# A change to a kernel

A Trainium2 kernel in raw Bass. Each change is traced through the code before it is run; then its result is given, and at the end why.

## The inputs

The reference program's inputs, by name, type and shape:

~~~text
x: float32 [6250, 256]
src: int32 [100000]
dst: int32 [100000]
L0_gnn_W1: float32 [6, 256, 256]
L0_gnn_b1: float32 [6, 256]
L0_gnn_g1: float32 [6, 256]
L0_gnn_be1: float32 [6, 256]
L0_gnn_W2: float32 [6, 256, 256]
L0_gnn_b2: float32 [6, 256]
L0_gnn_g2: float32 [6, 256]
L0_gnn_be2: float32 [6, 256]
L0_mix_kln_weight: float32 [8, 1, 32]
L0_mix_kln_bias: float32 [8, 1, 32]
L0_mix_vln_weight: float32 [8, 1, 32]
L0_mix_vln_bias: float32 [8, 1, 32]
L0_ffn_Wr: float32 [256, 8]
L0_ffn_br: float32 [8]
L0_ffn_W1: float32 [8, 256, 256]
L0_ffn_b1: float32 [8, 256]
L0_ffn_g1: float32 [8, 256]
L0_ffn_be1: float32 [8, 256]
L0_ffn_m1: float32 [8, 256]
L0_ffn_v1: float32 [8, 256]
L0_ffn_W2: float32 [8, 256, 256]
L0_ffn_b2: float32 [8, 256]
L0_ffn_g2: float32 [8, 256]
L0_ffn_be2: float32 [8, 256]
L0_ffn_m2: float32 [8, 256]
L0_ffn_v2: float32 [8, 256]
L0_ffn_Wo: float32 [8, 256, 256]
L0_ffn_bo: float32 [8, 256]
~~~

## The kernel

This version passes the check below. Parts that the changes do not touch are left out, as marked.

~~~python
import concourse.bass as bass
from concourse import mybir
from contextlib import ExitStack
P = 128
LANES = 16
def gps_layer(nc, N, E, x, src, dst, dst_next, base, gnn_w1, gnn_w2, gnn_par, mix_par, ffn_w, ffn_par, ffn_wr, ffn_br,
              ffn_bo, out):
    fp32, i32 = mybir.dt.float32, mybir.dt.int32
    bf16, i16, u8, f32r = mybir.dt.bfloat16, mybir.dt.int16, mybir.dt.uint8, mybir.dt.float32r
    ALU, ACT, AX = mybir.AluOpType, mybir.ActivationFunctionType, mybir.AxisListType
    D = gnn_w1.shape[3]
    FB = D // P
    L = gnn_w1.shape[0]
# ... lines 14 to 29 left out
    S = NC
    ST = ET // S
    GJ = 4
    QS = [0, 3, 6, 9]
# ... lines 34 to 40 left out
    N1 = S * G1
    GPS = len(QS)
    NGR = S * GPS
# ... lines 44 to 46 left out
    BP, BU = AT // BJ - 1, len(BUILDS)
    NBLD = S * BU
    BR = 3
    HB = [(0, 17), (17, 33), (33, 49)]
    BC = len(HB)
# ... lines 52 to 54 left out
    NBLK0 = NC * DU0
    QD = [0, 3, 6, 9, 12]
    N0 = N1 + (S - DU0) * GD
    NGR0 = NGR + (S - DU0) * len(QD)
    HALF0, MIX0, MIX_LAG = 2, 3, 3
    SETS = [(c, t0, t1) for c in range(NC) for t0, t1 in ((0, TA), (TA, CT))]
    CA = 4
    NAC = 3
    NL = 3
    PRE, NDG, W1G, W2A = 6, 74, 75, 3
# ... lines 65 to 70 left out
    assert all((b - a) * BW <= 512 for a, b in HB) and W1G > NDG and W1G + 2 * NC - 4 >= (S - 1) * G1 + QS[1] + 2
    assert W1G + 2 * NC - 2 < N1 and HN >= P
# ... lines 73 to 83 left out
    with ctx:
# ... lines 85 to 92 left out
        LD_AT = AC_AT + (NAC - 1) * AC_BYTES
# ... lines 94 to 112 left out
        assert 2 * QUAD_BYTES + AC_BYTES <= RB_AT and NT * UW <= RB_AT and len(Ac) == NAC
# ... lines 114 to 125 left out
        off_f, off_bad = temp(NBLD), temp(NBLD)
# ... lines 127 to 129 left out
        wide = temp(BR * BJ * NT * BW, bf16, 2).rearrange("p (i j n) -> p i j n", i=BR, j=BJ)
        assert place[0] <= YC_AT + YC_BYTES
        place[0] = YC_AT + YC_BYTES
        srcoh = temp(BR * BJ * P, bf16, 2).rearrange("p (i j n) -> p i j n", i=BR, j=BJ)
# ... lines 134 to 178 left out
        off_i = sb("off_i", [P, NBLD], i32)
        step_i = sb("step_i", [P, NBLD], i32)
# ... lines 181 to 189 left out
        par = sb("par", [P, L, 6, FB])
# ... lines 191 to 240 left out
        s_oh, s_gh, s_gl, s_mmq, s_ev, s_gt, s_add = (sem(f"s_{n}") for n in ("oh", "gh", "gl", "mmq", "ev", "gt", "add"))
        s_sh, s_sl, s_ac, s_dn, s_dad = (sem(f"s_{n}") for n in ("sh", "sl", "ac", "dn", "dad"))
        s_am, s_doh, s_dmm, s_aev = (sem(f"s_{n}") for n in ("am", "doh", "dmm", "aev"))
# ... lines 244 to 246 left out
        s_par, s_z1, s_z1e, s_bst, s_bn, s_bnsq, s_bnr, s_a1, s_z2, s_z2e = (
# ... lines 248 to 265 left out
        HALVES = 2 * NC
        W1_PARTS = HALVES + 1
        LAST_PART = (NC - 1) * CN + 2 * P
        LAND_USES = [(NBLK - k + NL - 1) // NL for k in range(NL)]
        LAND_USES0 = [(NBLK0 - k + NL - 1) // NL for k in range(NL)]
        def first_layer(l):
            return isinstance(l, int) and l == 0
        def units(l):
            return DU0 if first_layer(l) else S
        def quads(l):
            return N0 if first_layer(l) else N1
        def quads_before(l):
            return 0 if first_layer(l) else l * N1 + N0 - N1
        def groups_before(l):
            return 0 if first_layer(l) else l * NGR + NGR0 - NGR
        def blocks_before(l):
            return 0 if first_layer(l) else l * NBLK + NBLK0 - NBLK
        def tile_of(n):
            if n >= N1:
                u, q = divmod(n - N1, GD)
                return (DU0 + u) * ST + GS + q * GJ
            return n // G1 * ST + n % G1 * GJ
        def tiles(n):
            q, end, total = (n % G1, G1, GS) if n < N1 else ((n - N1) % GD, GD, AT)
# ... lines 290 to 292 left out
        SLOT_TILES = [sum(tiles(n) for n in range(q, N1, RQ)) for q in range(RQ)]
        GROUPS = [(u * G1 + a, u * G1 + b - 1) for u in range(S) for a, b in zip(QS, QS[1:] + [G1])]
        GROUPS += [(N1 + u * GD + a, N1 + u * GD + b - 1) for u in range(S - DU0) for a, b in zip(QD, QD[1:] + [GD])]
        GROUP_OF = [g for g, (a, b) in enumerate(GROUPS) for _ in range(a, b + 1)]
        def ends_group(n):
            return GROUP_OF[n] if 0 <= n < N0 and GROUPS[GROUP_OF[n]][1] == n else None
        CHUNKS = [4, 5, 6, 0, 1, 2, 3]
        def row_buffer(pos):
            return CHUNKS[pos % NRB] % NRB
# ... lines 302 to 305 left out
        def loaded(l, pos):
            i = row_buffer(pos)
            first = [p for p in range(NC) if row_buffer(p) == i]
            if first_layer(l):
                return (first.index(pos) + 1) * LANES
            later = [p for p in first if p >= NRB]
            return (len(first) + (l - 1) * len(later) + later.index(pos) + 1) * LANES
# ... lines 313 to 319 left out
        def halves_before(l):
            return range(0, 0 if first_layer(l) else PRE)
        def halves_at(l, n):
            if first_layer(l):
                j, m = n - N1 - HALF0, N0 - N1 - HALF0
                return range(j * 2 * NBLK0 // m, (j + 1) * 2 * NBLK0 // m) if j >= 0 else range(0)
            m = 2 * NBLK - PRE
            return range(PRE + min(n, NDG) * m // NDG, PRE + min(n + 1, NDG) * m // NDG)
        def set_at(n, lag):
            last = N0 - 1 - MIX_LAG - N1
            starts = [N1 + MIX0 + i * (last - MIX0) // (len(SETS) - 1) for i in range(len(SETS))]
            return starts.index(n - lag) if n - lag in starts else None
        def build_tiles(B):
            t, n = BUILDS[B % BU]
            return B // BU * AT + t, n
        def builds_at(n):
            return range(min(n, N1 - 1) * NBLD // (N1 - 1), min(n + 1, N1 - 1) * NBLD // (N1 - 1))
        def half_cols(c, h):
# ... lines 338 to 348 stand in the diff
            return bank[4 + g % 2]
        def build_bank(B, c):
            return bank[((0, 1, 6), (2, 3, 7))[B % 2][c]]
        PRODUCTS = ("p1", "p2", "p6", "p7", "p5", "p3", "p4")
        ACT_PARTS = ("p1", "c11", "c22", "c12", "c21")
        SUMS = ("c11", "v", "w", "c22", "u", "c12", "c21")
        READ_BY = {"p2": "c11", "p6": "v", "p7": "w", "p5": "u", "p3": "c12", "p4": "c21"}
        NSH = len(biased)
        FV0, FA0, FB0 = len(SUMS), CT, NSH
        def product(n, second, name):
            return (2 * n + second) * len(PRODUCTS) + PRODUCTS.index(name) + 1
        def product_bank(e, second, name):
            return bank[((2 * e + second) * len(PRODUCTS) + PRODUCTS.index(name)) % 4]
        def act_part(n, second, name):
            return (2 * n + second) * len(ACT_PARTS) + ACT_PARTS.index(name) + 1
        def summed(n, second, name):
            return (2 * n + second) * len(SUMS) + SUMS.index(name) + 1 + FV0
# ... lines 366 to 372 left out
        def _(sp):
# ... lines 374 to 394 left out
            def load_rows(l, pos):
                c = CHUNKS[pos]
                if pos >= NRB:
                    hold(sp, s_sl, l * NC + pos - NRB + 1)
                    if first_layer(l):
                        hold(sp, s_mv, (pos - NRB + 1) * 2 * N_MV)
                if not first_layer(l):
                    hold(sp, s_yd[c % NRB], stored(l, c + (NC - 1 - c) // NRB * NRB))
                sp.dma_start(Rb[row_buffer(pos)], y_t[:, c * CT:(c + 1) * CT, :]).then_inc(s_rl[row_buffer(pos)], LANES)
            def load_block(l, k):
                if k >= NL:
                    hold(sp, s_ac, 2 * blocks_before(l) + 2 * (k - NL) + 2)
                elif not first_layer(l):
                    hold(sp, s_ac, 2 * blocks_before(l))
                sp.dma_start(Land[k % NL].rearrange("p t w -> p (t w)"), adjacency[k % units(l), CHUNKS[k // units(l)]]
                             ).then_inc(s_ap[k % NL], LANES)
            def dense_loads(l):
                u = units(l)
                for k in range(NL, NC * u):
                    if k % u == (u + 2) // 2 and NRB <= k // u + 2 < NC:
                        load_rows(l, k // u + 2)
                    load_block(l, k)
            def stray_indices(l):
                if first_layer(l):
                    sp.wait_ge(s_flag, 1)
                strays = sp.value_load(flag[0:1, 0:1], min_val=0, max_val=ET * P)
                with sp.If(strays):
                    with sp.Fori(0, LG) as g:
# ... lines 423 to 429 stand in the diff
            for c in range(NC):
                if c + 2 < NC:
                    sp.wait_ge(s_xn, (c + 1) * CT)
                    sp.dma_start(xin[c % 2], x_t[:, (c + 2) * CT:(c + 3) * CT, :]).then_inc(s_x[c + 2], LANES)
                sp.wait_ge(s_zx, 2 * (c + 1))
                sp.dma_start(xn_cols[:, :, c * CN:(c + 1) * CN], Zt[:, :, c * CN:(c + 1) * CN]).then_inc(s_xt, LANES)
            sp.wait_ge(s_map, 4)
            sp.dma_start(src_rows, idx[:, :]).then_inc(s_sr, LANES)
            sp.wait_ge(s_sr, LANES)
            stray_indices(0)
            for i in range(2):
                sp.wait_ge(s_xs[i], (NC + 1 - i) // 2 * LANES)
            sp.wait_ge(s_fl[1], S // 2 * LANES)
            for pos in range(NRB):
                load_rows(0, pos)
# ... lines 445 to 452 left out
                for k in range(NL):
                    load_block(l, k)
                for c in range(NC):
                    store_rows(l, c)
                stray_indices(l)
                dense_loads(l)
            with sp.Fori(1, L - 1) as l:
                layer(l)
                load_weights(l)
            with sp.Fori(L - 1, L) as l:
                layer(l)
# ... lines 464 to 470 stand in the diff
                if c >= 2:
                    sp.wait_ge(s_ftr, (c - 1) * CT)
                sp.dma_start(mixin[c % 2], xn_cols[:, :, c * CN:(c + 1) * CN]).then_inc(s_mixin[c % 2], LANES)
                if c == 1:
                    for k in range(3):
                        for e in range(X):
                            sp.dma_start(We[:, k, e, :, :], ffn_w[k, e]).then_inc(s_wf, LANES)
            sp.wait_ge(s_logit, NC)
            sp.dma_start(bo_b, ffn_bo.partition_broadcast(P)).then_inc(s_bo, LANES)
            with sp.Fori(0, NC - 1) as c:
                sp.wait_ge(s_fa, FA0 + (c + 1) * X * CT)
# ... lines 482 to 490 left out
        def _(pool):
# ... lines 492 to 540 left out
            def gather(l, n):
                rows, s_rows, _ = gathered(l, n)
                turn = RQ0 if first_layer(l) else RQ
                if n >= turn:
                    hold(pool, s_mmq, quads_before(l) + n - turn + 1)
# ... lines 546 to 585 left out
            with pool.Fori(1, L) as l:
# ... lines 587 to 639 left out
        def _(pe):
# ... lines 641 to 654 left out
            def rows_of_h(l):
                for c in range(NC):
                    for m in range(YP):
                        parts = len(FIRST_ROWS) - 1
                        if c == 0 and 2 * m in FIRST_ROWS:
                            pe.wait_ge(s_h, (l - 1) * (NC - 1 + parts) + FIRST_ROWS.index(2 * m) + 1)
                        elif c > 0 and m == 0:
# ... lines 662 to 670 left out
            def quad(l, n):
                g, q = GROUP_OF[n], n % 2
                first, last_ = (n == e for e in GROUPS[g])
                pe.wait_ge(s_oh, quads_before(l) + n + 1)
                if first and g >= 2:
                    pe.wait_ge(s_add, groups_before(l) + g - 1)
                rows, s_rows, there = gathered(l, n)
                if first_layer(l):
                    pe.wait_ge(s_rows, there)
                else:
                    pe.wait_ge(s_gl, (l - 1) * N1 + n + 1)
                for j in range(tiles(n)):
                    start, stop = first and j == 0, last_ and j == tiles(n) - 1
                    if first_layer(l):
                        last = mm(group_bank(g)[:, 0:D], onehot[:, q, j, :].bitcast(fp32), rows[:, j, :],
                                  start=start, stop=stop)
                    else:
                        last = mm(group_bank(g)[:, 0:2 * D], onehot[:, q, j, :],
                                  Gsp[n % RQ][:, j, :, :].rearrange("p k f -> p (k f)"), start=start, stop=stop)
                last.then_inc(s_mmq, 1)
            def group_columns(l, g):
# ... lines 692 to 698 stand in the diff
                    with pe.Fori(0, LG) as g:
                        for j in range(EJ):
                            hold(pe, s_stray[j], (l * LG + g + 1) * LANES)
                        with pe.Fori(0, NT) as w:
                            n = (l * LG + g) * NT + w
                            pe.wait_ge(s_loh, n + 1)
                            for j in range(EJ):
                                last = mm(bank[7][:, 0:D], onehotL[:, j, :], stray_rows(l)[:, j, :],
                                          start=(j == 0), stop=(j == EJ - 1))
                            last.then_inc(s_lmm, 1)
                            pe.wait_ge(s_lev, n + 1)
                            for b in range(FB):
# ... lines 711 to 713 left out
            def build_adjacency(B):
                u, q, i = B // BU, B % BU, B % BR
                d = pe.value_load(step_i[0:1, B:B + 1], min_val=0, max_val=BW - 1) if q else None
                for c, (h0, h1) in enumerate(HB):
                    dest = build_bank(B, c)[:, 0:(h1 - h0) * BW]
                    if B >= 2:
                        pe.wait_ge(s_aev, (B - 2) * BC + c + 1)
                    t, n = build_tiles(B)
                    for j in range(n):
                        if c == 0:
                            pe.wait_ge(s_doh, 2 * (t + j + 1))
                        last = mm(dest, srcoh[:, i, j, :], wide[:, i, j, h0 * BW:h1 * BW],
                                  start=(j == 0), stop=(j == n - 1 and (n > 1 or not q)))
                        if q and j == 0:
                            k, e = (B - 1) % BR, build_tiles(B - 1)[1] - 1
                            first = mm(dest.rearrange("p (h w) -> p h w", w=BW)[:, :, 0], srcoh[:, k, e, :],
# ... lines 730 to 736 stand in the diff
                    pe.wait_ge(s_aev, NBLD * BC)
                    pe.wait_ge(s_mone, 2)
                c, t0, t1 = SETS[i]
                for t in range(t1 - t0):
                    for b in range(FB):
                        last = mm(bank[6 + b][:, 0:P + 1], mxc[i % 2][:, t, 1 + b * P:1 + (b + 1) * P],
                                  mxc[i % 2][:, t, b * (P + 1):(b + 1) * (P + 1)], start=(i == 0 and t == 0),
                                  stop=(i == len(SETS) - 1 and t == t1 - t0 - 1))
                last.then_inc(s_kv, 1)
            def mix_totals():
                pe.wait_ge(s_kvc, 5)
# ... lines 748 to 755 left out
            def dense_half(l, x_):
                k, h = x_ // 2, x_ % 2
                pos = k // units(l)
                if h == 0:
                    if k % units(l) == 0:
                        pe.wait_ge(s_sl, l * NC + pos + 1)
                    if k >= 2:
                        pe.wait_ge(s_dad, (blocks_before(l) + k - 1) * FB)
                pe.wait_ge(s_ac, 2 * blocks_before(l) + x_ + 1)
                for i in range(CA) if h == 0 else range(CA, CT):
                    for s in range(2):
# ... lines 767 to 773 stand in the diff
                if first_layer(l):
                    if i == 0:
                        pe.wait_ge(s_add, NGR0)
                elif i == W1_PARTS - 1:
                    pe.wait_ge(s_add, groups_before(l) + NGR)
                elif i == W1_PARTS - 2:
                    pe.wait_ge(s_add, groups_before(l) + NGR - 1)
                elif x_ == HALVES - 1:
                    pe.wait_ge(s_add, groups_before(l) + (S - 1) * GPS)
                elif h == 0:
                    pe.wait_ge(s_add, groups_before(l) + (c + 1) * GPS + 1)
                if i == 0:
                    pe.wait_ge(s_dad, blocks_before(l + 1) * FB)
                    hold(pe, s_w1, (l + 1) * LANES)
                if i >= 2:
                    last = max(k for k in range(i) if W1_ORDER[k][3] == h)
                    pe.wait_ge(s_z1e, l * W1_PARTS + last + 1)
                for fo in range(FB):
# ... lines 792 to 815 stand in the diff
                    if first_layer(l) and i == 1:
                        mix_totals()
            def w2_stage(l):
                hold(pe, s_w2, (l + 1) * LANES)
                for c in range(NC):
                    for h in range(2):
                        if c > 0 and h == 0 or c == 0 and h == 1:
                            pe.wait_ge(s_a1, l * (NC + 2) + c + FB + h + (c > 0))
                        n0, n1 = half_cols(c, h)
                        if c > 0:
                            pe.wait_ge(s_z2e, l * HALVES + 2 * c + h - 1)
                        for fo in range(FB):
                            for b in range(FB):
                                if c == h == fo == 0:
                                    pe.wait_ge(s_a1, l * (NC + 2) + b + 1)
                                last = mm(bank[2 * h + fo][:, 0:HN], W2[:, b, fo * P:(fo + 1) * P],
                                          Zt[:, b, n0:n1], start=(b == 0), stop=(b == FB - 1))
# ... lines 833 to 850 left out
            for l in range(1, L):
# ... lines 852 to 889 left out
            def hidden(c, e, second):
# ... lines 891 to 899 left out
                for i, name in enumerate(PRODUCTS):
# ... lines 901 to 910 left out
                    elif i > 4:
# ... lines 912 to 927 left out
            def ffn_step(c, e, final):
# ... lines 929 to 931 left out
                elif not final:
# ... lines 933 to 941 left out
        def _(act):
# ... lines 943 to 952 left out
                    last.then_inc(s_zx, 1)
            def affine(c, func, s, n0=0, n1=CN, each=False):
                for b in range(FB):
                    z = Zt[:, b, c * CN + n0:c * CN + n1]
                    last = af(z, z, func, bias=bsh[:, b:b + 1], scale=bsc[:, b:b + 1])
                    if each or b == FB - 1:
                        last.then_inc(s, 1)
            def rows_of_h():
                for a, b in zip(FIRST_ROWS, FIRST_ROWS[1:]):
                    affine(0, ACT.Relu, s_h, a * P, b * P)
                for c in range(1, NC):
# ... lines 964 to 970 stand in the diff
                    act.wait_ge(s_rc, ((l - 1) * NC + CHUNKS[pos] + 1) * YP)
                nc.scalar.copy(Ych[pos % 2][:, :, 0, :], Rb[row_buffer(pos)]).then_inc(s_sh, 1)
            def quad_high(l, n):
                rows, s_rows, there = gathered(l, n)
                act.wait_ge(s_rows, there)
                if n >= RQ:
                    act.wait_ge(s_mmq, quads_before(l) + n - RQ + 1)
                nc.scalar.copy(Gsp[n % RQ][:, 0:tiles(n), 0, :], rows[:, 0:tiles(n), :]).then_inc(s_gh, 1)
            def cast_half(l, x_):
                k, h = x_ // 2, x_ % 2
                if h == 0:
# ... lines 982 to 995 stand in the diff
                    last = nc.scalar.copy(Zt[:, fo, n0:n1], z1_bank(h, fo)[:, 0:n1 - n0])
                last.then_inc(s_z1e, 1)
            def bn_sqrt(n):
                act.wait_ge(s_bn, n * N_BN + FB)
                af(bsd[:, :], bmv[:, :, 1], ACT.Sqrt, bias=eps_bn[:, 0:1]).then_inc(s_bnsq, 1)
            def w2_stage(l, first):
                def evict(c):
                    for h in range(2):
                        n0, n1 = half_cols(c, h)
                        act.wait_ge(s_z2, (l * HALVES + 2 * c + h + 1) * FB)
                        for fo in range(FB):
                            if 2 * c + h == HALVES - 1:
                                act.wait_ge(s_bst, ((l + 1) * (W1_PARTS + HALVES) - 1) * FB + fo + 1)
                            last = nc.scalar.copy(Zt[:, fo, n0:n1], bank[2 * h + fo][:, 0:HN])
# ... lines 1010 to 1024 left out
                    act.wait_ge(s_bnr, 2 * l + 2)
            def mixing(i):
                act.wait_ge(s_mv, i * N_MV + 5)
                m = (SETS[i][2] - SETS[i][1]) * HEADS
                af(mh[:, 2, 0:m], mh[:, 1, 0:m], ACT.Sqrt, scale=1.0 / (HC - 1)).then_inc(s_msq, 1)
            def clear_block(u):
                if u >= 2:
                    act.wait_ge(s_fl[u % 2], u // 2 * LANES)
                nc.scalar.copy(Aclear[u % 2], zero[:, 0:1].broadcast_to([P, NT * UW // 4])).then_inc(s_am, 1)
            def move_adjacency(B):
                u, q = B // BU, B % BU
                w = BW if build_tiles(B)[1] == BJ else BWL
# ... lines 1037 to 1046 stand in the diff
                act.wait_ge(s_aev, (u + 1) * BU * BC)
                act.dma_start(adjacency[u].rearrange("c p w -> p c w"),
                              Abuf[u % 2].rearrange("p (c t) w -> p c (t w)", c=NC)).then_inc(s_fl[u % 2], LANES)
            def gather_stage(l):
                if first_layer(l):
                    clear_block(0)
                    for B in range(NBLD):
                        move_adjacency(B)
                        if B % BU == BU // 2 and B // BU + 1 < S:
# ... lines 1056 to 1062 stand in the diff
                    cast_half(l, x_)
                    if x_ % 2 and k % units(l) == 1 and k // units(l) + 1 < NC:
                        high_terms(l, k // units(l) + 1)
                high_terms(l, 0)
                if first_layer(l):
                    for n in range(N1, N0):
                        for x_ in halves_at(l, n):
                            half(x_)
                        if set_at(n, 1) is not None:
                            mixing(set_at(n, 1))
                else:
# ... lines 1074 to 1082 stand in the diff
                    evict_z1(l, i)
            def normalised(c):
                ln_sqrt(c)
                act.wait_ge(s_lsh, c + 1)
                if c >= 2:
                    act.wait_ge(s_tr, 2 * (c - 1))
                    act.wait_ge(s_xs[c % 2], c // 2 * LANES)
                for k in range(CT):
                    af(xn2[c % 2][:, k, :], xin[c % 2][:, k, :], ACT.Identity, bias=lsh[:, c % 2, k:k + 1],
                       scale=lsc[:, c % 2, k:k + 1]).then_inc(s_xn, 1)
                act.wait_ge(s_xn, (c + 1) * CT)
                act.dma_start(y_t[:, c * CT:(c + 1) * CT, :], xn2[c % 2]).then_inc(s_xs[c % 2], LANES)
# ... lines 1095 to 1109 left out
            for l in range(1, L):
# ... lines 1111 to 1114 left out
            w2_stage(L - 1, False)
# ... lines 1116 to 1158 left out
        def _(dve):
# ... lines 1160 to 1195 left out
            def low_terms(l, pos):
                dve.wait_ge(s_sh, l * NC + pos + 1)
                tt(Ych[pos % 2][:, :, 1, :], Rb[row_buffer(pos)], Ych[pos % 2][:, :, 0, :].bitcast(fp32),
                   ALU.subtract).then_inc(s_sl, 1)
            def quad_low(l, n):
                dve.wait_ge(s_gh, (l - 1) * N1 + n + 1)
                m = tiles(n)
                tt(Gsp[n % RQ][:, 0:m, 1, :], gathered(l, n)[0][:, 0:m, :], Gsp[n % RQ][:, 0:m, 0, :].bitcast(fp32),
                   ALU.subtract).then_inc(s_gl, 1)
            def one_hots(l, n):
                t = tile_of(n)
                if n >= 2:
                    dve.wait_ge(s_mmq, quads_before(l) + n - 1)
                for j in range(tiles(n)):
                    last = tsc(onehot[:, n % 2, j, :], iota[:, :], rel[:, t + j:t + j + 1], None, ALU.is_equal)
                last.then_inc(s_oh, 1)
# ... lines 1212 to 1218 stand in the diff
                    tsc(srcoh[:, i, j, :], iota16[:, 0:P], slo[:, t:t + 1], None, ALU.is_equal).then_inc(s_doh, 1)
                    tsc(wide[:, i, j, :], iota16[:, :], key[:, t:t + 1], None, ALU.is_equal).then_inc(s_doh, 1)
            def mix_ones():
                dve.wait_ge(s_fl[(S - 1) % 2], (S - 1) // 2 * LANES + LANES)
                for i in range(2):
                    V.tensor_copy(mxc[i][:, :, ::MW - 1], ones[:, 0:TA * 2].rearrange("p (t o) -> p t o", o=2)
                                  ).then_inc(s_mone, 1)
            def mix_set(i, second):
                c, t0, t1 = SETS[i]
                n, m = t1 - t0, (t1 - t0) * HEADS
                hv = lambda a: a.rearrange("p t (h c) -> p t h c", c=HC)
                mv = lambda k: mh[:, k, 0:m].rearrange("p (t h) -> p t h", h=HEADS)
# ... lines 1231 to 1263 left out
                step(stt(mvec, bv, float(N), mvec, ALU.mult, ALU.add))
                for b in range(FB):
                    m, f = kvacc[:, b, :], slice(b * P, (b + 1) * P)
                    step(tt(m, m, wv[:, f], ALU.mult))
                    step(stt(m, bv[:, f], mcol[:, 0, b:b + 1], m, ALU.mult, ALU.add))
                    step(tsc(m, m, mcol[:, 1, b:b + 1], None, ALU.mult))
                    step(stt(m, mvec[:, f], mcol[:, 2, b:b + 1], m, ALU.mult, ALU.add))
                    step(tt(m, m, headmask[:, :], ALU.mult))
                for b in range(FB):
                    last = tt(kvacc[:, b, :], kvacc[:, b, :], ident[:, :], ALU.add)
                last.then_inc(s_mm, 1)
# ... lines 1275 to 1281 stand in the diff
                    V.tensor_reduce(grow[:, g % 2, :], group_bank(g)[:, 0:2 * D].rearrange("p (k f) -> p f k", k=2),
                                    AX.X, ALU.add).then_inc(s_ev, 1)
# ... lines 1284 to 1290 stand in the diff
                    dve.wait_ge(s_dad, blocks_before(l) * FB + dense)
                win = Zt[:, :, ds(first, P)]
                tt(win, win, group_bank(g)[:, 0:D].rearrange("p (b w) -> p b w", b=FB),
                   ALU.add).then_inc(s_add, 1)
# ... lines 1295 to 1301 stand in the diff
                    if not (first_layer(l) and k == 0 and b == 0):
                        dve.wait_ge(s_dad, (blocks_before(l) + k) * FB + b)
                    win = Zt[:, b, ds(first, UW)]
                    tt(win, win, bank[2 * (k % 2) + b][:, 0:UW], ALU.add).then_inc(s_dad, 1)
            def part_stats(k, n0, n1):
                for b in range(FB):
                    V.bn_stats(bst[:, b, k, :], Zt[:, b, n0:min(n1, N)]).then_inc(s_bst, 1)
            def bank_stats(k, h, n, there, value):
                for b in range(FB):
                    dve.wait_ge(there, value + b + 1)
                    V.bn_stats(bst[:, b, k, :], z1_bank(h, b)[:, 0:n]).then_inc(s_bst, 1)
            def z1_stats(l, i):
                _, n0, n1, h = W1_ORDER[i]
                if i < W1_PARTS - 1:
# ... lines 1316 to 1322 stand in the diff
                    with dve.Fori(0, LG) as g:
                        with dve.Fori(0, NT) as w:
                            n = (l * LG + g) * NT + w
                            V.tensor_scalar(relL[:, :], rest[:, ds(g * EJ, EJ)], wstart[:, ds(w, 1)], None,
                                            ALU.subtract).then_inc(s_lr, 1)
                            dve.wait_ge(s_lr, n + 1)
                            V.tensor_tensor(onehotL, iota[:, :].unsqueeze(1).broadcast_to([P, EJ, P]),
                                            relL[:, :].unsqueeze(2).broadcast_to([P, EJ, P]),
                                            ALU.is_equal).then_inc(s_loh, 1)
                            dve.wait_ge(s_lmm, n + 1)
                            V.tensor_copy(grow[:, 0, :], bank[7][:, 0:D]).then_inc(s_lev, 1)
# ... lines 1334 to 1339 left out
            def gather_stage(l):
                dense = [0]
                def after_half(x_, groups):
                    if x_ % 2:
                        add_dense(l, x_ // 2, groups)
                        dense[0] += FB
                        if x_ // 2 % units(l) == 2 and x_ // 2 // units(l) + 1 < NC:
                            low_terms(l, x_ // 2 // units(l) + 1)
# ... lines 1348 to 1353 left out
                for n in range(quads(l)):
                    if first_layer(l) and n < N1:
                        for B in builds_at(n):
                            build_one_hots(B)
                    elif not first_layer(l):
# ... lines 1359 to 1361 left out
                    if ends_group(n - 1) is not None:
                        group_rows(l, ends_group(n - 1))
                    for x_ in halves_at(l, n - 1) if n > 0 else ():
                        after_half(x_, added)
                    if ends_group(n - 2) is not None:
                        add_group(l, ends_group(n - 2), dense[0])
                        added += 1
                    if n > 1 and w1_at(l, n - 2) is not None:
                        z1_stats(l, w1_at(l, n - 2))
                    if first_layer(l):
                        if n == N1:
                            low_terms(l, 0)
                        if set_at(n, 0) == 0:
                            mix_ones()
                        if set_at(n, 2) is not None:
                            mix_set(set_at(n, 2), True)
                        if set_at(n, 0) is not None:
                            mix_set(set_at(n, 0), False)
                g = GROUP_OF[quads(l) - 1]
                group_rows(l, g)
                for x_ in halves_at(l, quads(l) - 1):
                    after_half(x_, added)
                if g > added:
                    add_group(l, g - 1, dense[0])
                add_group(l, g, dense[0])
# ... lines 1387 to 1392 stand in the diff
                        mix_matrix()
            def bn_coefficients(l, second):
                n, o, parts = 2 * l + second, 3 * second, (W1_PARTS, HALVES)[second]
                hold(dve, s_bst, (l * (W1_PARTS + HALVES) + W1_PARTS + second * HALVES) * FB)
                step = steps(s_bn, n * N_BN, N_BN)
                for b in range(FB):
                    step(V.bn_aggr(bmv[:, b, :], bst[:, b, 0:parts, :].rearrange("p a s -> p (a s)")))
                step(tt(bmu[:, :], bmv[:, :, 0], parl[:, o, :], ALU.add))
                step(tt(bmu[:, :], parl[:, o, :], bmu[:, :], ALU.subtract))
                dve.wait_ge(s_bnsq, n + 1)
                step(V.reciprocal(brs[:, :], bsd[:, :]))
# ... lines 1404 to 1407 left out
            def w2_stage(l):
                bn_coefficients(l, 0)
                for c in range(NC):
                    for h in range(2):
# ... lines 1412 to 1414 left out
                        else:
                            bank_stats(2 * c + h, h, N - half_cols(c, h)[0], s_z2, (l * HALVES + 2 * c + h) * FB)
# ... lines 1417 to 1443 left out
            def group_windows():
# ... lines 1445 to 1450 left out
                for a, b, n in ((0, GS, GPS), (GS, ST, len(QD))):
                    m = (TG + [ST])[TG.index(a) + 1] - a
# ... lines 1453 to 1566 left out
            for l in range(1, L):
# ... lines 1568 to 1607 left out
            def hidden(n, e, second):
                dest = (h1T, h2T)[second]
                c11, c12, c21, c22 = (block_of(dest, i, h) for i in range(FB) for h in range(2))
                def plus(name, to, a, needs, product_):
                    dve.wait_ge(s_fh, product(n, second, product_))
                    if needs is None:
# ... lines 1614 to 1645 left out
def kernel(**inputs):
# ... lines 1647 to 1652 left out
    L = a["L0_gnn_W1"].shape[0]
    X = a["L0_ffn_W1"].shape[0]
    FB = D // P
# ... lines 1656 to 1697 left out
~~~

## The check

Each version is built for the chip and then run in the instruction-level simulator with its race detector on. The run must end, and the outputs must be finite and agree with the reference within bounds. A version can fail by a data race, a semaphore race, a deadlock, NaN or inf, wrong values, a read of memory that it has not written, or a refusal by the build. The simulator fills memory that was never written with NaN and refuses most reads of bytes that still belong to an earlier tile.

## Change 1, to the kernel above

~~~diff
--- before.py
+++ after.py
@@ -338,11 +338,32 @@
             return c * CN + h * HN, c * CN + (h + 1) * HN
         W1_ORDER = [(x_, *half_cols(x_ // 2, x_ % 2), x_ % 2) for x_ in (*range(HALVES - 2), HALVES - 1)]
         W1_ORDER += [(HALVES - 2, (NC - 1) * CN, LAST_PART, 0), (HALVES - 2, LAST_PART, (NC - 1) * CN + HN, 1)]
+        def w1_step(i):
+            return W1G + i + (i == W1_PARTS - 2)
         def w1_at(l, n):
-            i = n - W1G
-            return i if not first_layer(l) and 0 <= i < W1_PARTS - 1 else None
+            at_ = [w1_step(i) for i in range(W1_PARTS - 1)]
+            return at_.index(n) if not first_layer(l) and n in at_ else None
         def w1_rest(l):
             return range(0 if first_layer(l) else W1_PARTS - 1, W1_PARTS)
+        STEP_OF = {x_: n for n in range(N1) for x_ in halves_at(1, n)}
+        def dense_done(l, x_):
+            if first_layer(l):
+                return s_dn, x_ + 1
+            if x_ < PRE:
+                return s_dn, 2 * NBLK0 + (l - 1) * PRE + x_ + 1
+            return s_mmq, quads_before(l) + STEP_OF[x_] + 1
+        def columns_done(l, g):
+            if first_layer(l):
+                return s_gt, g + 1
+            if g == NGR - 1:
+                return s_gt, NGR0 + l
+            return s_mmq, quads_before(l) + GROUPS[g][1] + 2
+        def z1_done(l, i):
+            if first_layer(l):
+                return s_z1, (i + 1) * FB
+            if i == W1_PARTS - 1:
+                return s_z1, (W1_PARTS + l) * FB
+            return s_mmq, quads_before(l) + w1_step(i) + 1
         def pair_tiles(m):
             return 2 if m < YP - 1 else CT - 2 * (YP - 1)
         def group_bank(g):
@@ -423,7 +444,7 @@
                         sp.wait_ge(s_ladd, 1 + (l * LG + g) * NT)
                         sp.dma_start(idxL[:, :], src_rows[:, ds(g * EJ, EJ)]).then_inc(s_lix, LANES)
             def load_weights(l):
-                sp.wait_ge(s_z1, (l + 1) * W1_PARTS * FB)
+                sp.wait_ge(s_z1, (W1_PARTS + l) * FB)
                 sp.dma_start(W1[:, :, :], gnn_w1[ds(l + 1, 1)].rearrange("l p b f -> (l p) b f")).then_inc(s_w1, LANES)
                 sp.wait_ge(s_z2, (l + 1) * HALVES * FB)
                 sp.dma_start(W2[:, :, :], gnn_w2[ds(l + 1, 1)].rearrange("l p b f -> (l p) b f")).then_inc(s_w2, LANES)
@@ -464,7 +485,7 @@
             sp.wait_ge(s_sl, L * NC)
             sp.wait_ge(s_sh, L * NC)
             sp.wait_ge(s_mmq, quads_before(L))
-            sp.wait_ge(s_dn, 2 * blocks_before(L))
+            sp.wait_ge(s_dn, 2 * NBLK0 + (L - 1) * PRE)
             for c in range(NC):
                 sp.dma_start(Xrow[:, c * CT:(c + 1) * CT, :], x_t[:, c * CT:(c + 1) * CT, :]).then_inc(s_x[c], LANES)
             for c in range(NC):
@@ -692,7 +713,8 @@
                 pe.wait_ge(s_ev, groups_before(l) + g + 1)
                 for b in range(FB):
                     last = tr(group_bank(g)[:, b * P:(b + 1) * P], grow[:, g % 2, b * P:(b + 1) * P], ident[:, :])
-                last.then_inc(s_gt, 1)
+                if columns_done(l, g)[0] is s_gt:
+                    last.then_inc(s_gt, 1)
             def general_pass(l):
                 strays = pe.value_load(flag[0:1, 0:1], min_val=0, max_val=ET * P)
                 with pe.If(strays):
@@ -730,7 +752,7 @@
                                        wide[:, k, e, h0 * BW:h1 * BW].rearrange("p (h w) -> p h w", w=BW)[
                                            :, :, ds(d, 1)].rearrange("p h o -> p (h o)"), start=False, stop=(n == 1))
                             last = first if n == 1 else last
-                    last.then_inc(s_dmm, 1)
+                last.then_inc(s_dmm, 1)
             def mix_products(i):
                 pe.wait_ge(s_mv, (i + 1) * N_MV)
                 if i == 0:
@@ -767,7 +789,8 @@
                         for b in range(FB):
                             last = mm(bank[2 * (k % 2) + b][:, 0:UW], Ych[pos % 2][:, i, s, b * P:(b + 1) * P],
                                       Ac[x_ % NAC][:, i - CA * h, :], start=(i == 0 and s == 0), stop=(i == CT - 1 and s == 1))
-                last.then_inc(s_dn, 1)
+                if dense_done(l, x_)[0] is s_dn:
+                    last.then_inc(s_dn, 1)
             def w1_part(l, i):
                 x_, n0, n1, h = W1_ORDER[i]
                 c = x_ // 2
@@ -792,24 +815,29 @@
                     for b in range(FB):
                         last = mm(z1_bank(h, fo)[:, 0:n1 - n0], W1[:, b, fo * P:(fo + 1) * P], Zt[:, b, n0:n1],
                                   start=(b == 0), stop=(b == FB - 1))
-                    last.then_inc(s_z1, 1)
+                    if z1_done(l, i)[0] is s_z1:
+                        last.then_inc(s_z1, 1)
             def gather_stage(l):
                 general_pass(l)
                 for x_ in halves_before(l):
                     dense_half(l, x_)
                 for n in range(quads(l)):
-                    quad(l, n)
-                    if first_layer(l) and n < N1:
-                        for B in builds_at(n):
-                            build_adjacency(B)
+                    if first_layer(l):
+                        quad(l, n)
+                        if n < N1:
+                            for B in builds_at(n):
+                                build_adjacency(B)
                     for x_ in halves_at(l, n):
                         dense_half(l, x_)
                     if ends_group(n - 1) is not None:
                         group_columns(l, ends_group(n - 1))
-                    if first_layer(l) and set_at(n, MIX_LAG) is not None:
-                        mix_products(set_at(n, MIX_LAG))
-                    if w1_at(l, n) is not None:
-                        w1_part(l, w1_at(l, n))
+                    if first_layer(l):
+                        if set_at(n, MIX_LAG) is not None:
+                            mix_products(set_at(n, MIX_LAG))
+                    else:
+                        if w1_at(l, n) is not None:
+                            w1_part(l, w1_at(l, n))
+                        quad(l, n)
                 group_columns(l, GROUP_OF[quads(l) - 1])
                 for i in w1_rest(l):
                     w1_part(l, i)
@@ -964,7 +992,7 @@
                     affine(c, ACT.Relu, s_h)
             def high_terms(l, pos):
                 if pos >= 2:
-                    act.wait_ge(s_dn, 2 * blocks_before(l) + (pos - 1) * 2 * units(l))
+                    act.wait_ge(*dense_done(l, (pos - 1) * 2 * units(l) - 1))
                 if first_layer(l) or pos >= NRB:
                     act.wait_ge(s_rl[row_buffer(pos)], loaded(l, pos))
                 else:
@@ -982,14 +1010,14 @@
                     uses = 0 if first_layer(l) else (l - 1) * LAND_USES[k % NL] + LAND_USES0[k % NL]
                     act.wait_ge(s_ap[k % NL], (uses + k // NL + 1) * LANES)
                 if x_ >= NAC:
-                    act.wait_ge(s_dn, 2 * blocks_before(l) + x_ - NAC + 1)
+                    act.wait_ge(*dense_done(l, x_ - NAC))
                 if first_layer(l) and x_ == NAC - 1:
                     act.wait_ge(s_fl[(S - 1) % 2], (S - 1) // 2 * LANES + LANES)
                 t0, t1 = (0, CA) if h == 0 else (CA, CT)
                 nc.scalar.copy(Ac[x_ % NAC][:, 0:t1 - t0, :], Land[k % NL][:, t0:t1, :]).then_inc(s_ac, 1)
             def evict_z1(l, i):
                 _, n0, n1, h = W1_ORDER[i]
-                act.wait_ge(s_z1, (l * W1_PARTS + i + 1) * FB)
+                act.wait_ge(*z1_done(l, i))
                 for fo in range(FB):
                     if i == W1_PARTS - 1:
                         act.wait_ge(s_bst, (l * (W1_PARTS + HALVES) + i) * FB + fo + 1)
@@ -1037,10 +1065,10 @@
                 off = act.value_load(off_i[0:1, B:B + 1], min_val=0, max_val=UW - w)
                 if q == 0:
                     act.wait_ge(s_am, u + 1)
+                act.wait_ge(s_dmm, B + 1)
                 for c, (h0, h1) in enumerate(HB):
                     if q:
                         act.wait_ge(s_aev, (B - 1) * BC + c + 1)
-                    act.wait_ge(s_dmm, B * BC + c + 1)
                     nc.scalar.copy(Abuf[u % 2][:, h0:h1, ds(off, w)], build_bank(B, c)[:, 0:(h1 - h0) * BW].rearrange(
                         "p (h w) -> p h w", w=BW)[:, :, 0:w]).then_inc(s_aev, 1)
             def store_block(u):
@@ -1056,7 +1084,7 @@
                             clear_block(B // BU + 1)
                         if B % BU == BU - 1:
                             store_block(B // BU)
-                    act.wait_ge(s_dmm, NBLD * BC)
+                    act.wait_ge(s_dmm, NBLD)
                     act.wait_ge(s_doh, DT * 2)
                 def half(x_):
                     k = x_ // 2
@@ -1074,9 +1102,9 @@
                     for x_ in halves_before(l):
                         half(x_)
                     for n in range(N1):
-                        quad_high(l, n)
                         for x_ in halves_at(l, n):
                             half(x_)
+                        quad_high(l, n)
                         if n > 0 and w1_at(l, n - 1) is not None:
                             evict_z1(l, w1_at(l, n - 1))
                 for i in w1_rest(l):
@@ -1212,7 +1240,7 @@
             def build_one_hots(B):
                 i = B % BR
                 if B >= BR:
-                    dve.wait_ge(s_dmm, (B - BR + 2) * BC)
+                    dve.wait_ge(s_dmm, B - BR + 2)
                 first, n = build_tiles(B)
                 for j in range(n):
                     t = first + j
@@ -1275,7 +1303,7 @@
             def group_rows(l, g):
                 dve.wait_ge(s_mmq, quads_before(l) + GROUPS[g][1] + 1)
                 if g >= 2:
-                    dve.wait_ge(s_gt, groups_before(l) + g - 1)
+                    dve.wait_ge(*columns_done(l, g - 2))
                 if first_layer(l):
                     V.tensor_copy(grow[:, g % 2, :], group_bank(g)[:, 0:D]).then_inc(s_ev, 1)
                 else:
@@ -1284,7 +1312,7 @@
             def add_group(l, g, dense):
                 u, i = divmod(g, GPS) if g < NGR else (DU0 + (g - NGR) // len(QD), GPS + (g - NGR) % len(QD))
                 first = dve.value_load(gb_i[0:1, u, i:i + 1], min_val=0, max_val=N - 1)
-                dve.wait_ge(s_gt, groups_before(l) + g + 1)
+                dve.wait_ge(*columns_done(l, g))
                 if not (first_layer(l) and g == 0):
                     dve.wait_ge(s_add, groups_before(l) + g)
                 if dense or not first_layer(l):
@@ -1295,7 +1323,7 @@
             def add_dense(l, k, groups):
                 u = k % units(l)
                 first = dve.value_load(sb_i[0:1, u:u + 1], min_val=0, max_val=N - 1)
-                dve.wait_ge(s_dn, 2 * blocks_before(l) + 2 * k + 2)
+                dve.wait_ge(*dense_done(l, 2 * k + 1))
                 if groups or not first_layer(l):
                     dve.wait_ge(s_add, groups_before(l) + groups)
                 for b in range(FB):
@@ -1316,7 +1344,7 @@
                     dve.wait_ge(s_z1e, l * W1_PARTS + i + 1)
                     part_stats(i, n0, n1)
                 else:
-                    bank_stats(i, h, n1 - n0, s_z1, (l * W1_PARTS + i) * FB)
+                    bank_stats(i, h, n1 - n0, s_z1, z1_done(l, i)[1] - FB)
             def general_pass(l):
                 strays = dve.value_load(flag[0:1, 0:1], min_val=0, max_val=ET * P)
                 with dve.If(strays):
@@ -1387,6 +1415,8 @@
                 one_hots(l + 1, 0)
                 if first_layer(l):
                     mix_sums()
+                elif w1_at(l, N1 - 2) is not None:
+                    z1_stats(l, w1_at(l, N1 - 2))
                 for i in w1_rest(l):
                     z1_stats(l, i)
                     if first_layer(l) and i == 1:
~~~

### Trace

1. The hunks, in order.
- Helpers: `w1_step` puts part `W1_PARTS - 2` one step later. `dense_done`, `columns_done` and `z1_done` give a (semaphore, value) pair, which after layer 0 is mostly `s_mmq`.
- `load_weights`: the `s_z1` target becomes `(W1_PARTS + l) * FB`.
- SP tail: the `s_dn` target becomes `2 * NBLK0 + (L - 1) * PRE`.
- `group_columns`, `dense_half`, `w1_part`: increments of `s_gt`, `s_dn`, `s_z1` become conditional.
- `build_adjacency`: `s_dmm` rises once per B instead of once per bank. `move_adjacency`, `build_one_hots` and the final ACT wait follow.
- PE `gather_stage`: in later layers `quad` moves to the end of the step.
- ACT: `quad_high` moves behind the halves, and the waits use the helpers.
- DVE: the waits use the helpers, and a `z1_stats(l, w1_at(l, N1 - 2))` is added after the loop.

2. Sizes. `CHUNKS` has 7 entries, so NC = 7, and `S = NC` gives S = 7. HALVES = 14 and W1_PARTS = 15. The assert `W1G + 2 * NC - 4 >= (S - 1) * G1 + QS[1] + 2` reads 85 >= 6*G1 + 5, so G1 <= 13. The old largest w1 step was 75 + 13 = 88. The old DVE loop reached only `w1_at(l, n - 2)` with n <= N1 - 1, so N1 >= 91. Hence G1 = 13 and N1 = 91. NBLK is taken as NC*S = 49, which agrees with `HALVES`-style use `NC * u` in `dense_loads`. The later halves number 98 - 6 = 92 over 74 steps: one or two per step.

3. Does a later quad's increment prove that the earlier PE work is done? At step n the order is dense halves, `group_columns(ends_group(n - 1))`, `w1_part`, `quad(l, n)`, whose last matmul raises `s_mmq` to `quads_before + n + 1`. The Trainium skill's TensorE page states that MATMULs start and complete in program order, only LDWEIGHTS being pulled ahead; its transpose is a matmul as well. So `STEP_OF[x_] + 1` covers half x_. A group ending at e has its columns at step e + 1, covered by e + 2, which is the value used. A part at `w1_step(i)` is covered by `w1_step(i) + 1`. All three values are exact.

4. The remaining explicit counts. `s_dn`: layer 0 gives 2*NBLK0, each later layer PRE = 6; target `2 * NBLK0 + (l - 1) * PRE + x_ + 1` matches, as does the SP tail. `s_gt`: layer 0 gives NGR0, later layers one each (the group ending at 90, after the loop); `NGR0 + l` matches. `s_z1`: layer 0 gives 15*FB, later layers FB from part 14; `(W1_PARTS + l) * FB` matches for l = 0 and for l >= 1. `bank_stats` starts from that value minus FB and adds b + 1: correct per bank.

5. Does `load_weights` overwrite W1 too soon? Part 14 is the last reader and is in program order behind the others; its final increment covers them.

6. Can ACT deadlock, since `quad_high(n)` now follows `half(x_)`? `cast_half` waits `dense_done(l, x_ - NAC)`, NAC = 3. If x_ - 3 lay in step n, ACT would wait for quad n, which needs `quad_high(n)`. With at most two halves per step, x_ - 3 lies in step n - 1 or earlier. Step 0: the range is PRE to PRE + 92//74, that is x_ = 6; x_ - 3 = 3 < PRE uses `s_dn`. `high_terms(pos)` runs after half 14(pos - 1) + 3 and waits for half 14(pos - 1) - 1, four earlier. No cycle.

7. Can PE hang in `dense_half` before quad n? Block k waits `s_dad` for block k - 2, whose last half is x_ - 3, in step n - 1 at latest. DVE adds it at its step n by `halves_at(l, n - 1)`, after `quad_low(n)` and `group_rows` for n - 1. Those need `quad_high(n)` and `s_mmq` = n, that is quad n - 1. Quad n is not needed. Lines 1359 to 1361 are left out, but a `one_hots(l, n + 1)` there would need only `quads_before + n`.

8. Can PE hang in `w1_part` before quad n? DVE can finish step n with quad n - 1 done, so it has added every group ending at n - 2 or earlier.
- Part 0, step 75: needs all dense adds; the last halves are at step 73, added at DVE step 74.
- h == 0, c = 5, part 10, step 85: group index 24 ends at 6*13 + 2 = 80 <= 83.
- Part 12, x_ = 13, step 87: index 23 ends at 77 <= 85.
- Part 13, step 89: `NGR - 1` groups, index 26 ends at 78 + 8 = 86 <= 87.
- Part 14 runs after the loop, and waits for NGR adds.

9. z1 eviction order. Part 12 waits for part 11 (same h), evicted at ACT step 87 after `s_mmq` = 87, that is quad 86; PE stands at step 87 before quad 87. Part 13 (step 89) is evicted at ACT n = 90 with `s_mmq` = 90. Every part from 0 to 13 has its step inside range(91).

10. Is each part's statistics pass issued once? DVE's loop reaches step 88: parts 0 to 12 (75 to 87), with step 88 empty. Part 13 sits at 89 = N1 - 2, exactly the added call, followed by `w1_rest` = {14}. `s_bst` stays in part order. The added call follows `add_group(l, g, ...)`, so PE's part 14 is not held by it through `s_add`; ACT's eviction of part 14 waits for its bank statistics. No circle.

11. `s_dmm`. PE raises it after the c loop, so B + 1 covers all three banks. PE's build B waits `s_aev` only for B - 2, so waiting for a whole build cannot close a loop. One-hot slot B % 3 was read by builds B - 3 and, through `(B - 1) % BR`, B - 2; count B - 1 = B - BR + 2 covers both. With n == 1, `last = first` is the last issued matmul.

12. PSUM. `quad` still waits for `s_add` of g - 2 before reusing `bank[4 + g % 2]`, and the transposes go to the other group's bank. `group_rows(g)` overwrites `grow[:, g % 2]` only after the columns of g - 2. The final mm wait `quads_before(L)` lies behind every dense half (step 73 at most).

13. Weighing. No fault remains on the printed lines. The riskiest spot is part 13 at step 89, the tightest place for both its `s_add` wait and its statistics; `w1_step` with the added `z1_stats(l, w1_at(l, N1 - 2))` closes it. Some risk stays with left-out users of the changed semaphores. The forecast is a pass.

Verdict before the run: it passes the check (chance of passing: 88 in 100).

### Result

The version passed the check. It also gave the right result on a Trainium2 chip.

## Why change 1 passed

A near version deadlocked:

~~~text
DeadlockException: Deadlock detected!
simulate(): machine quiescent with 49 timeline(s) still parked — deadlock:
  core 0 I-19758: parked on SemWait { wait: SyncWait { sync_type: semaphore, id: 200, ant_name: Some("s_a1"), wait_mode: sem_ge_imm, wait_value: Some(10), wait_reg: None }, receive_overhead_ns: 29 }
  core 0 I-3073: parked on SemWait { wait: SyncWait { sync_type: semaphore, id: 121, ant_name: Some("s_yd1"), wait_mode: sem_ge_reg, wait_value: None, wait_reg: Some("Pool_tmp_3070") }, receive_overhead_ns: 8 }
[cut]
~~~

From that version to this one:

~~~diff
--- before.py
+++ after.py
@@ -1416,4 +1416,6 @@
                 if first_layer(l):
                     mix_sums()
+                elif w1_at(l, N1 - 2) is not None:
+                    z1_stats(l, w1_at(l, N1 - 2))
                 for i in w1_rest(l):
                     z1_stats(l, i)
~~~

The fragile place is the statistics of part 13. `w1_step` moves that part to step 75 + 13 + 1 = 89, while the DVE loop issues `z1_stats(l, w1_at(l, n - 2))` only up to n = 90, that is step 88. `w1_rest` holds only part 14 in later layers. The lines `elif w1_at(l, N1 - 2) is not None:` and `z1_stats(l, w1_at(l, N1 - 2))` issue the missing one; N1 = 7 * 13 = 91, so N1 - 2 is 89.

The near version lacks exactly those lines. In layer 1, DVE then posts statistics for parts 0 to 12 and 14, 14 * FB increments of `s_bst`. ACT's eviction of part 14 waits for 14 * FB + `fo` + 1 above the layer base, so even its first wait is never met; `hold(dve, s_bst, ...)` in `bn_coefficients` wants 15 * FB. No coefficients means no `s_a1`. The message shows `s_a1` awaited at 10, which is `l * (NC + 2) + b + 1` with l = 1, NC = 7, b = 0: PE's first `s_a1` wait in `w2_stage(1)`, behind the `hold` on `s_w2`. The `s_yd1` wait is likely a later consequence.

The rule, from the code: every part must post its FB `s_bst` counts once.

The trace in hindsight. The forecast was right. Step 10 decided it: parts 0 to 12 inside the loop, part 13 at 89 = N1 - 2 in the added call, part 14 in `w1_rest`. The near run confirms that this call is needed. Step 2 took NBLK = 49, whose defining line is left out; step 7 placed `quad_low(n)` and `one_hots(l, n + 1)` in left-out lines. The result settles for this simulator run the doubt about left-out users of the changed semaphores; the chip run shows a right result there.

To carry over. When a change delays one item of a software-pipelined schedule, recount the last trip of every engine's loop that handles it with a lag, and check that each item still posts its semaphore counts exactly once.
